# A change to a kernel

A Trainium2 kernel in raw Bass. Each change is traced through the code before it is run; then its result is given, and at the end why.

## The inputs

The reference program's inputs, by name, type and shape:

~~~text
x: float32 [32, 56, 128]
ctx_768: float32 [32, 1500, 96]
g_xattn: float32 [4]
g_ffn: float32 [4]
L0_xattn_Wq: float32 [128, 128]
L0_xattn_bq: float32 [128]
L0_xattn_Wk: float32 [96, 128]
L0_xattn_bk: float32 [128]
L0_xattn_Wv: float32 [96, 128]
L0_xattn_bv: float32 [128]
L0_xattn_Wo: float32 [128, 128]
L0_xattn_bo: float32 [128]
L0_xattn_ln_gamma: float32 [128]
L0_xattn_ln_beta: float32 [128]
L0_ffn_gate_w: float32 [128, 64]
L0_ffn_gate_b: float32 [64]
L0_ffn_w1: float32 [64, 128, 512]
L0_ffn_b1: float32 [64, 512]
L0_ffn_w2: float32 [64, 512, 128]
L0_ffn_b2: float32 [64, 128]
L1_xattn_Wq: float32 [128, 1024]
L1_xattn_Wk: float32 [96, 1024]
L1_xattn_Wv: float32 [96, 1024]
L1_xattn_Wo: float32 [1024, 128]
L1_xattn_bo: float32 [128]
L1_ffn_router_w: float32 [128, 16]
L1_ffn_wg_r: float32 [16, 128, 32]
L1_ffn_wu_r: float32 [16, 128, 32]
L1_ffn_wd_r: float32 [16, 32, 128]
L1_ffn_wg_s: float32 [2, 128, 64]
L1_ffn_wu_s: float32 [2, 128, 64]
L1_ffn_wd_s: float32 [2, 64, 128]
L2_xattn_W_d2v: float32 [128, 96]
L2_xattn_b_d2v: float32 [128]
L2_xattn_W_img: float32 [128, 128]
L2_xattn_b_img: float32 [128]
L2_xattn_W_txt: float32 [128, 128]
L2_xattn_b_txt: float32 [128]
L2_xattn_W_att0: float32 [64, 128]
L2_xattn_b_att0: float32 [64]
L2_xattn_W_att1: float32 [64, 128]
L2_xattn_b_att1: float32 [64]
L2_xattn_W_f1: float32 [512, 256]
L2_xattn_b_f1: float32 [512]
L2_xattn_W_f2: float32 [128, 512]
L2_xattn_b_f2: float32 [128]
L2_ffn_gate_w: float32 [128, 8]
L2_ffn_sw_gate: float32 [128, 128]
L2_ffn_sw_up: float32 [128, 128]
L2_ffn_sw_down: float32 [128, 128]
L2_ffn_ew_gate: float32 [8, 128, 128]
L2_ffn_ew_up: float32 [8, 128, 128]
L2_ffn_ew_down: float32 [8, 128, 128]
L3_xattn_Wq: float32 [128, 128]
L3_xattn_bq: float32 [128]
L3_xattn_Wk: float32 [96, 128]
L3_xattn_bk: float32 [128]
L3_xattn_Wv: float32 [96, 128]
L3_xattn_bv: float32 [128]
L3_xattn_Wo: float32 [128, 128]
L3_xattn_bo: float32 [128]
L3_ffn_w1: float32 [512, 128]
L3_ffn_b1: float32 [512]
L3_ffn_w2: float32 [128, 512]
L3_ffn_b2: float32 [128]
~~~

## The kernel

This version passes the check below. Parts that the changes do not touch are left out, as marked.

~~~python
from contextlib import ExitStack
import numpy as np
import concourse.bass as bass
from concourse import mybir
F32 = mybir.dt.float32
F32R = mybir.dt.float32r
BF16 = mybir.dt.bfloat16
I16 = mybir.dt.int16
I32 = mybir.dt.int32
U32 = mybir.dt.uint32
ALU = mybir.AluOpType
ACT = mybir.ActivationFunctionType
AX = mybir.AxisListType
B, NQ, D = 32, 56, 128
NK, DC = 1500, 96
T = B * NQ
# ... lines 17 to 19 left out
NT = T // TT
H = 16
HQ = H * NQ
HALF = HQ // 2
DH = 8
VW = 2 * (DH + 1)
KT, KP = 12, 125
# ... lines 27 to 33 left out
        self.sem = nc.alloc_semaphore(name)
# ... lines 35 to 39 left out
        self.nc, self.ctx, self.d, self.out = nc, ctx, d, out
        self.ps = ctx.enter_context(nc.psum_tensor("ps", [128, 8, 512], F32))
        self.xT = self.sb("xT", [D, T])
        self.xn = self.sb("xn", [D, T])
        self.OT = self.sb("OT", [D, T])
        self.J = self.sb("J", [128, 128])
        self.ones = self.sb("ones", [128, 128])
        self.ident = self.sb("ident", [128, 128])
# ... lines 48 to 53 left out
    def sb(self, name, shape, dt=F32, ctx=None):
        return (ctx or self.ctx).enter_context(self.nc.sbuf_tensor(name, shape, dt))
    def sig(self, name):
        s = Signal(self.nc, f"{name}_{self.part}")
        self.signals.append(s)
        return s
# ... lines 60 to 64 left out
                def _(pool):
                    nc.clear_and_free_semaphores([s.sem for s in old])
# ... lines 67 to 81 left out
        def link(ins):
            ins.then_inc(s.sem, 1)
            s.base += 1
            eng.wait_ge(s.sem, s.base)
# ... lines 86 to 90 left out
def v(core, name, p=128):
    n = VECS.index(name)
    return core.vec[0:p, n:n + 1]
# ... lines 94 to 99 left out
        def _(sp):
            sp.dma_start(core.xT[:, :], d["xT"]).then_inc(loaded.sem, 16)
            sp.dma_start(core.vec[:, :], d["vec"]).then_inc(loaded.sem, 16)
            sp.dma_start(g_in[:, :], d["gates"]).then_inc(loaded.sem, 16)
            sp.wait_ge(loaded.sem, 48)
        @block.scalar
        def _(act):
            act.wait_ge(loaded.sem, 48)
            nc.scalar.activation(core.tg[:, :], g_in[:, :], ACT.Tanh).then_inc(consts.sem, 1)
        @block.vector
        def _(dve):
            nc.vector.memset(core.J[:, :], 1.0 / D).then_inc(consts.sem, 1)
            nc.vector.memset(core.ones[:, :], 1.0).then_inc(consts.sem, 1)
            nc.vector.memset(core.eps[:, :], LN_EPS).then_inc(consts.sem, 1)
# ... lines 114 to 128 left out
def layer_norm(core, src, dst, tag, finish=None):
    nc, ps = core.nc, core.ps
# ... lines 131 to 138 left out
        def columns(c):
            return slice(c * CH, (c + 1) * CH)
# ... lines 141 to 156 left out
            def _(act):
                for c in range(NCH):
                    act.wait_ge(cen.sem, cen.at(c + 1))
                    nc.scalar.activation(x2[:, columns(c)], xc[:, columns(c)], ACT.Square).then_inc(sq.sem, 1)
                act.wait_ge(var.sem, var.at(1))
                nc.scalar.activation(sd[:, :], ps[:, 4, 0:CH], ACT.Sqrt, bias=core.eps[:, :]).then_inc(std.sem, 1)
# ... lines 163 to 183 left out
        def _(dve):
            link = core.linker(dve, "dve")
            link(nc.vector.scalar_tensor_tensor(out=core.xT[:, :], in0=src[:, :],
                                                scalar=core.tg[:, gate:gate + 1], in1=core.xT[:, :],
                                                op0=ALU.mult, op1=ALU.add))
# ... lines 189 to 199 left out
        projected, squared, reduced, maxed, summed, ones_row = (core.sig(f"cs_{n}") for n in (
            "projected", "squared", "reduced", "maxed", "summed", "ones_row"))
# ... lines 202 to 213 left out
            def _(pool):
                nc.gpsimd.memset(ct[DC:KA, :, :], 1.0).then_inc(ones_row.sem, 1)
# ... lines 216 to 275 left out
            def _(sp):
                sp.dma_start(wq[:, :], d["L0_Wq"]).then_inc(w_in.sem, 16)
# ... lines 278 to 314 left out
def attention(core, L, src, bo, scale=1.0, keep_max=True, clip=None, rk=None, dh=8, csum=None):
# ... lines 316 to 322 left out
    values = None
    if few:
        values = (core.sb(f"{L}_wve", [KA, H // 2 * VW], F32, outer),
                  core.sb(f"{L}_woe", [128, 4, D], F32, outer),
                  [core.sb(f"{L}_values{s}", [KP, KT, H // 2, 32], F32, outer) for s in range(2)])
# ... lines 328 to 347 left out
    nc, d, ps = core.nc, core.d, core.ps
# ... lines 349 to 367 left out
            def _(sp):
                for dst, name in loads:
                    sp.dma_start(dst, d[f"{L}_{name}"]).then_inc(w_in.sem, 16)
                sp.wait_ge(w_in.sem, nw)
# ... lines 372 to 405 left out
    nc, ps = core.nc, core.ps
# ... lines 407 to 460 left out
    nc, d, ps = core.nc, core.d, core.ps
    NPB = B // 2
# ... lines 463 to 466 left out
    S = {n: core.sig(f"{L}_{n}").sem for n in NAMES}
# ... lines 468 to 470 left out
        def sb(n, shape, dt=F32, c=ctx):
            return core.sb(f"{L}_{n}", shape, dt, c)
# ... lines 473 to 477 left out
            turn, rest = sb("turn", [D, D], c=c1), sb("q_rest", [D, T], c=c1)
# ... lines 479 to 509 left out
                def _(act):
                    act.wait_ge(S["q_turned"], 1)
# ... lines 512 to 528 left out
        P = sb("p", [KP, 2, HQ])
# ... lines 530 to 546 left out
        def columns(c):
            return slice(c * 500, (c + 1) * 500)
# ... lines 549 to 683 left out
                act.sem_inc(S["exped"], 2)
# ... lines 685 to 780 left out
def attend_half(core, tag, qp, N, bo, half, keep_max, clip, rk, ok, values, ctx):
    nc, d, ps = core.nc, core.d, core.ps
    S = core.attend
# ... lines 784 to 786 left out
    P = core.sb(f"{tag}_p", [KP, 2, HQ], F32, ctx)
# ... lines 788 to 804 left out
    if clip is not None:
        LB = [core.sb(f"{tag}_lb{s}", [KP, HQ], F32, ctx) for s in range(2)]
# ... lines 807 to 816 left out
    def query(i, s, a, rows):
        return qp[0:rows, bass.ds(2 * i + s, 1), a * HALF:(a + 1) * HALF].rearrange("p o n -> p (o n)")
    def pairs(eng, body, last=1):
# ... lines 820 to 932 left out
                mm.then_inc(S["projected"].sem, 1)
            def columns(t, j):
                return t.rearrange("p (s r j q) -> p (s r) j q", s=2, j=2, q=NQ)[:, :, j, :]
# ... lines 936 to 950 left out
                mm.then_inc(S["projected"].sem, 1)
# ... lines 952 to 983 left out
                mm.then_inc(S["scored"].sem, 1)
# ... lines 985 to 997 left out
                    mm.then_inc(S["weighed"].sem, 1)
# ... lines 999 to 1002 left out
                mm.then_inc(S["weighed"].sem, 1)
# ... lines 1004 to 1080 left out
            act.sem_inc(S["exped"].sem, 2)
# ... lines 1082 to 1111 left out
                                         scale=sc).then_inc(S["exped"].sem, 1)
# ... lines 1113 to 1117 left out
            dve.sem_inc(S["weighed"].sem, 2)
# ... lines 1119 to 1176 left out
            def copy_values(i, s, g):
                dve.wait_ge(*at("values_made", 8 * i + 4 * s + g + 1))
                w = H // 2 * VW
                nc.vector.tensor_copy(VS[s][:, 3 * g:3 * g + 3, :, 0:VW],
                                      ps[0:KP, 5, 0:3 * w].rearrange("p (t m c) -> p t m c", t=3, c=VW)
                                      ).then_inc(S["values_copied"].sem, 1)
# ... lines 1183 to 1251 left out
    S = {n: core.sig(f"{L}_{n}") for n in [*WIDE, "ones_set"]}
# ... lines 1253 to 1260 left out
    nc, d, ps = core.nc, core.d, core.ps
# ... lines 1262 to 1264 left out
    def sb(name, shape, dt=F32):
        return core.sb(f"{tag}_{name}", shape, dt, ctx)
# ... lines 1267 to 1273 left out
    P = sb("p", [KP, 2, HQ])
# ... lines 1275 to 1297 left out
    def pairs(eng, body, last=1):
# ... lines 1299 to 1410 left out
                mm.then_inc(S["projected"].sem, 1)
# ... lines 1412 to 1424 left out
                mm.then_inc(S["scored"].sem, 1)
# ... lines 1426 to 1434 left out
                mm.then_inc(S["weighed"].sem, 1)
# ... lines 1436 to 1467 left out
            act.sem_inc(S["exped"].sem, 2)
# ... lines 1469 to 1488 left out
                                         ).then_inc(S["exped"].sem, 1)
# ... lines 1490 to 1494 left out
            dve.sem_inc(S["weighed"].sem, 2)
# ... lines 1496 to 1528 left out
        self.turn, self.r = turn, r
# ... lines 1530 to 1547 left out
    nc, d, ps = core.nc, core.d, core.ps
    S = {n: core.sig(f"{L}_{n}").sem for n in CLIP_SIGNALS}
# ... lines 1550 to 1558 left out
    nc, d, ps = core.nc, core.d, core.ps
# ... lines 1560 to 1565 left out
            def _(sp):
                for dst, name in ((wva, "WvA"), (wo, "Wo")):
                    sp.dma_start(dst[:, :, :], d[f"{L}_{name}"]).then_inc(w_in.sem, 16)
                sp.wait_ge(w_in.sem, 32)
            @block.tensor
            def _(pe):
                pe.wait_ge(w_in.sem, 32)
                for h in range(H):
                    mm = nc.tensor.matmul(ps[0:KA, 4 + h // 4, h % 4 * D:(h % 4 + 1) * D], wva[:, h, :],
                                          wo[:, h, :], start=True, stop=True)
                mm.then_inc(made.sem, 1)
            @block.vector
            def _(dve):
                dve.wait_ge(made.sem, 1)
                for g in range(4):
                    nc.vector.tensor_copy(N[:, 4 * g:4 * g + 4, :].rearrange("p h n -> p (h n)"),
                                          ps[0:KA, 4 + g, :]).then_inc(copied.sem, 1)
def clipped_pass(core, L, S, src, bo, scale, clip, ok, ctx):
    nc, d, ps = core.nc, core.d, core.ps
    def sb(n, shape, dt=F32, c=ctx):
        return core.sb(f"{L}_{n}", shape, dt, c)
# ... lines 1587 to 1595 left out
    P = sb("p", [128, 2, HQ])
    LB = sb("lb", [128, 2, HQ])
# ... lines 1598 to 1612 left out
    def columns(c):
        return slice(c * 500, (c + 1) * 500)
# ... lines 1615 to 1809 left out
            def turn(b):
                pe.wait_ge(S["parts"], b.lin(8, 8))
                nc.tensor.transpose(ps[0:24, 5, 0:TT], ST[:, 0:24], core.ident[0:TT, 0:TT])
                nc.tensor.transpose(ps[0:8, 5, 128:128 + TT], ST[:, 24:32], core.ident[0:TT, 0:TT]
                                    ).then_inc(S["turned"], 1)
# ... lines 1815 to 1969 left out
            def copy_turned(b):
                act.wait_ge(S["turned"], b.lin(1, 1))
                nc.scalar.activation(LBT[:, :], ps[0:8, 5, 128:128 + TT], ACT.Copy)
                nc.scalar.activation(MT[:, :], ps[0:24, 5, 0:TT], ACT.Copy).then_inc(S["turn_copied"], 1)
# ... lines 1974 to 2096 left out
    nc, ps = core.nc, core.ps
# ... lines 2098 to 2135 left out
        link(nc.vector.scalar_tensor_tensor(out=V, in0=hot, scalar=-1e30, in1=V, op0=ALU.mult, op1=ALU.add))
# ... lines 2137 to 2140 left out
        self.turn, self.r = turn, r
# ... lines 2142 to 2161 left out
def experts0(core, gate):
    nc, d, ps = core.nc, core.d, core.ps
# ... lines 2164 to 2167 left out
    with ExitStack() as ctx:
        def sb(n, shape, dt=F32, c=ctx):
            return core.sb(f"moe_{n}", shape, dt, c)
# ... lines 2171 to 2182 left out
        with ExitStack() as c1:
            gw, gb = sb("gw", [D, E0], c=c1), sb("gb", [TT, E0], c=c1)
            xnn = sb("xnn", [TT, NT, D], c=c1)
            V, im, tmp, mask, cum = (sb(n, [TT, NT, E0], c=c1) for n in ("V", "im", "tmp", "mask", "cum"))
# ... lines 2187 to 2327 left out
                    def body(n):
                        if (n + NS).there():
                            sp.wait_ge(S["y_made"], n.lin(1, 1))
                            load_rows(n + NS)
                            load_weights(sp, (n + NS).lin(1, 0), n.r % NS)
# ... lines 2333 to 2437 left out
                    def body(n):
                        gelu(n)
                        if (n - 1).there():
                            store(n - 1)
# ... lines 2442 to 2445 left out
        with ExitStack() as c3:
            yr = [sb(f"yr{k}", [TT, NT, D], c=c3) for k in range(TOPK0)]
            S = {n: core.sig(f"moe_{n}").sem for n in ("gathered0", "gathered1", "gathered2", "mixed",
# ... lines 2449 to 2482 left out
def gated_experts(core, L, n_exp, n_chunk, eps, gate):
    nc, d, ps = core.nc, core.d, core.ps
    EA = n_exp + 1
    with ExitStack() as ctx:
        def sb(n, shape, dt=F32):
            return core.sb(f"{L}f_{n}", shape, dt, ctx)
# ... lines 2489 to 2491 left out
        V, im, tmp, hot0, hot1 = (sb(n, [TT, NT, n_exp]) for n in ("V", "im", "tmp", "hot0", "hot1"))
# ... lines 2493 to 2499 left out
        S = {n: core.sig(f"{L}f_{n}").sem for n in names}
# ... lines 2501 to 2503 left out
        with nc.Block() as block:
            @block.sync
            def _(sp):
                for dst, n in ((wr[:, :], "wr"), (ex[:, :, :], "ex"), (wg[:, :, :], "wg"),
                               (wu[:, :, :], "wu"), (wd[:, :, :], "wd")):
                    sp.dma_start(dst, d[f"{L}_{n}"]).then_inc(S["w_in"], 16)
                sp.wait_ge(S["w_in"], 80)
            @block.gpsimd
            def _(pool):
                nc.gpsimd.iota(imi[:, :], pattern=[[1, n_exp]], base=-n_exp,
                               channel_multiplier=0).then_inc(S["iota"], 1)
# ... lines 2515 to 2527 left out
            def _(act):
                act.wait_ge(S["shifted"], 1)
                nc.scalar.activation(V[:, :, :], V[:, :, :], ACT.Exp).then_inc(S["exped"], 1)
            @block.vector
            def _(dve):
# ... lines 2533 to 2538 left out
                nc.vector.tensor_tensor(V[:, :, :], lg, bc(mx[:, :]), ALU.subtract).then_inc(S["shifted"], 1)
                dve.wait_ge(S["exped"], 1)
# ... lines 2541 to 2559 left out
        feed_forward(core, S, n_chunk, (wg, wu, wd), (sg, t1, hh), gate, ex=ex, combT=combT)
def feed_forward(core, S, n_chunk, weights, bufs, gate, ex=None, combT=None, b1=None, b2=None):
    nc, ps = core.nc, core.ps
    wg, wu, wd = weights
    sg, t1, hh = bufs
    with nc.Block() as block:
# ... lines 2566 to 2593 left out
        def _(act):
            if wu is None:
                act.sem_inc(S["hidden"], 2)
            with act.Fori(0, NCH) as i:
                for c in range(n_chunk):
                    s = c % 2
                    act.wait_ge(S["lifted"], n_of(i, c) + 1)
                    if wu is None:
                        act.wait_ge(S["lowered"], free(i, c))
                        nc.scalar.activation(hh[:, s, :], ps[:, 3 * s, 0:CH], ACT.Gelu,
                                             bias=b1[c]).then_inc(S["hidden"], 1)
# ... lines 2605 to 2608 left out
        def _(dve):
            dve.sem_inc(S["lowered"], 2)
            dve.sem_inc(S["added"], 1)
            if wu is not None:
                dve.sem_inc(S["hidden"], 2)
# ... lines 2614 to 2634 left out
def binarized_mlp(core, gate):
    nc, d, ps = core.nc, core.d, core.ps
    with ExitStack() as ctx:
        def sb(n, shape):
            return core.sb(f"bin_{n}", shape, F32, ctx)
# ... lines 2640 to 2644 left out
        S = {n: core.sig(f"bin_{n}").sem for n in ("w_in", "signed", "binarized", "turned", "lifted",
                                                    "hidden", "lowered", "added", "biased2")}
        with nc.Block() as block:
            @block.sync
            def _(sp):
                sp.dma_start(w[:, 0:4, :], d["L3_w1"]).then_inc(S["w_in"], 16)
                sp.dma_start(w[:, 4:8, :], d["L3_w2"]).then_inc(S["w_in"], 16)
            @block.scalar
            def _(act):
                act.wait_ge(S["w_in"], 32)
                nc.scalar.activation(sgn[:, :, :], w[:, :, :], ACT.Sign).then_inc(S["signed"], 1)
            @block.vector
            def _(dve):
# ... lines 2658 to 2670 left out
                dve.wait_ge(S["turned"], 1)
                link(nc.vector.tensor_copy(wT[:, :, :].rearrange("p (a c) n -> p a (c n)", a=2), ps[:, 0:2, :]))
            @block.tensor
            def _(pe):
# ... lines 2675 to 2678 left out
                mm.then_inc(S["turned"], 1)
# ... lines 2680 to 2686 left out
class Bit:
    def __init__(self, core, ctx):
        self.core, self.ctx = core, ctx
# ... lines 2690 to 2696 left out
        self.turned, self.one, self.spread = (core.sig(f"bit_{n}") for n in ("turned", "one", "spread"))
    def weight(self, n):
        return list(BITS).index(n)
def quantize_weights(core, bit):
    nc, d, ps = core.nc, core.d, core.ps
    with ExitStack() as ctx:
# ... lines 2703 to 2705 left out
        hi = core.sb("bitw_hi", [128, 1024], F32, ctx)
        lo = core.sb("bitw_lo", [128, 1024], F32, ctx)
        w_in, summed, spread = (core.sig(f"bitw_{n}") for n in ("in", "summed", "spread"))
        with nc.Block() as block:
            @block.sync
            def _(sp):
                for n in BITS:
                    sp.dma_start(w[n][:, :, :], d[f"bit_{n}"]).then_inc(w_in.sem, 16)
            @block.tensor
            def _(pe):
                pe.wait_ge(summed.sem, 1)
                nc.tensor.matmul(ps[:, 0, 0:len(BITS)], core.ones[:, :], tot[:, :], start=True,
                                 stop=True).then_inc(spread.sem, 1)
            @block.vector
            def _(dve):
# ... lines 2721 to 2728 left out
                nc.vector.tensor_copy(hi[:, 0:1], tot[:, 0:1]).then_inc(summed.sem, 1)
# ... lines 2730 to 2742 left out
def input_scale(core, bit, col, p, k, weights):
    nc, ps = core.nc, core.ps
    with nc.Block() as block:
        @block.tensor
        def _(pe):
            nc.tensor.transpose(ps[0:1, 0, 0:p], col, core.ident[0:p, 0:p]).then_inc(bit.turned.sem, 1)
            pe.wait_ge(bit.one.sem, bit.one.at(1))
            nc.tensor.matmul(ps[:, 1, 0:1], core.ones[0:1, :], bit.small[0:1, 0:1], start=True,
                             stop=True).then_inc(bit.spread.sem, 1)
        @block.vector
        def _(dve):
            link = core.linker(dve, "dve")
            dve.wait_ge(bit.turned.sem, bit.turned.at(1))
# ... lines 2756 to 2767 left out
def image_pass(core, bit, V, n_in, k, w_in, w_out, amax, isum, last=False):
    nc, d, ps = core.nc, core.d, core.ps
    tag = f"img{k}"
    first = n_in == DC
    with ExitStack() as ctx:
# ... lines 2773 to 2777 left out
        S = {n: core.sig(f"{tag}_{n}").sem for n in ("y_in0", "y_in1", "valued", "scaled", "rounded",
                                                      "lifted", "kept", "absed", "maxed")}
        inv = bit.inv[0:n_in, k:k + 1]
        with nc.Block() as block:
# ... lines 2782 to 2794 left out
            def _(act):
                if not last:
                    act.sem_inc(S["kept"], 2)
                with act.Fori(0, B // 2) as i:
                    for s in range(2):
                        n = 2 * i + s
                        if not first:
                            act.wait_ge(S["scaled"], n + 1)
                            j = bit.weight(w_in)
                            nc.scalar.activation(Y[s][:, :], V[:, bass.ds(n * NK, NK)], ACT.Identity,
                                                 scale=bit.out[:, j:j + 1],
                                                 bias=v(core, w_in)).then_inc(S["valued"], 1)
                    for s in range(2):
                        n = 2 * i + s
                        if not last:
                            act.wait_ge(S["lifted"], n + 3)
                            o = ps[:, 4 * s:4 * s + 3, 0:500]
                            act.wait_ge(S["maxed"], n + 1)
                            j = bit.weight(w_out)
                            nc.scalar.activation(A[s][:, :].rearrange("p (a m) -> p a m", a=3), o, ACT.Abs,
                                                 scale=bit.out[:, j:j + 1], bias=v(core, w_out)
                                                 ).then_inc(S["absed"], 1)
                            sums = {} if isum is None else {"accum_out": isum[:, bass.ds(n, 1)]}
                            nc.scalar.activation(V[:, bass.ds(n * NK, NK)].rearrange("p (a m) -> p a m", a=3),
                                                 o, ACT.Copy, **sums).then_inc(S["kept"], 1)
            @block.vector
            def _(dve):
                link = core.linker(dve, "dve")
                dve.sem_inc(S["scaled"], 2)
                dve.sem_inc(S["rounded"], 2)
                dve.sem_inc(S["maxed"], 2)
                with dve.Fori(0, B // 2) as i:
# ... lines 2827 to 2843 left out
                    if not last:
                        for s in range(2):
                            n = 2 * i + s
                            dve.wait_ge(S["absed"], n + 1)
                            nc.vector.tensor_reduce(mx[:, bass.ds(n, 1)], A[s][:, :], AX.X,
                                                    ALU.max).then_inc(S["maxed"], 1)
                if not last:
                    dve.wait_ge(S["maxed"], B + 2)
                    link(nc.vector.tensor_reduce(amax[:, :], mx[:, :], AX.X, ALU.max))
            if not last:
                @block.tensor
                def _(pe):
                    pe.sem_inc(S["lifted"], 2)
                    with pe.Fori(0, B // 2) as i:
                        for s in range(2):
                            n = 2 * i + s
                            pe.wait_ge(S["rounded"], n + 3)
                            pe.wait_ge(S["kept"], n + 1)
                            for a in range(3):
# ... lines 2863 to 3026 stand in the diff
    link(nc.vector.tensor_scalar(dst, tmp, -MAGIC, None, ALU.add))
def bit_linear(core, bit, name, q, dst, relu, tag):
    nc, ps = core.nc, core.ps
    p, kt, outs = BITS[name]
    j = bit.weight(name)
    S = {n: core.sig(f"{tag}_{n}").sem for n in ("made", "copied")}
    no = outs // 128
    with nc.Block() as block:
# ... lines 3035 to 3046 left out
        def _(act):
            for o in range(no):
                bias = v(core, name if no == 1 else f"{name}_{o}")
                for c in range(NCH):
                    n = o * NCH + c
                    act.wait_ge(S["made"], n + 1)
                    nc.scalar.activation(dst[:, o, c * CH:(c + 1) * CH], ps[:, n % 8, 0:CH],
                                         ACT.Relu if relu else ACT.Identity, scale=bit.out[:, j:j + 1],
                                         bias=bias).then_inc(S["copied"], 1)
def bit_attention(core, amax):
    nc, ps = core.nc, core.ps
    with ExitStack() as ctx:
        bit = Bit(core, ctx)
        FU = core.sb("bit_fused", [D, 1, T], F32, ctx)
# ... lines 3061 to 3064 left out
        with ExitStack() as c1:
            V = core.sb("bit_V", [128, B * NK], I16, c1)
# ... lines 3067 to 3072 left out
            def with_block(f):
                with nc.Block() as block:
                    @block.vector
                    def _(dve):
                        f(core.linker(dve, "dve"))
            with ExitStack() as c2:
                tmp = core.sb("bit_tmp", [D, T], F32, c2)
                q = core.sb("bit_qx", [D, T], BF16, c2)
                tm = core.sb("bit_tm", [128, 1], F32, c2)
                with_block(lambda link: link(nc.vector.tensor_reduce(
                    tm[:, :], core.xn[:, :], AX.X, ALU.max, apply_absolute_value=True)))
                input_scale(core, bit, tm[:, :], 128, 3, ["txt"])
# ... lines 3085 to 3092 stand in the diff
            hh = core.sb("bit_hh", [D, 4, T], F32, c2)
            tm = core.sb("bit_tm2", [128, 4], F32, c2)
            j = bit.weight("img")
            def inputs(link):
                link(nc.vector.tensor_scalar(avg[:, :], isum[:, :], bit.out[:, j:j + 1], None, ALU.mult))
                link(nc.vector.tensor_scalar(avg[:, :], avg[:, :], 1.0 / NK, v(core, "img"), ALU.mult, ALU.add))
                link(nc.vector.tensor_reduce(tm[:, 0:1], FU[:, 0, :], AX.X, ALU.max, apply_absolute_value=True))
                link(nc.vector.tensor_reduce(tm[:, 1:2], avg[:, :], AX.X, ALU.max, apply_absolute_value=True))
                link(nc.vector.tensor_tensor(tm[:, 2:3], tm[:, 0:1], tm[:, 1:2], ALU.max))
            def rounded(link):
                quantized(core, bit, link, qf[:, 0, :], FU[:, 0, :], 4, tmp[:, 0, :])
# ... lines 3104 to 3118 left out
        core = Core(nc, ctx, d, out)
# ... lines 3120 to 3131 left out
                def _(dve):
                    link = core.linker(dve, "dve")
                    link(nc.vector.tensor_tensor(core.OT[:, :], core.OT[:, :], qp[:, :], ALU.add))
# ... lines 3135 to 3169 left out
        def _(sp):
            sp.dma_start(core.out, core.xT[:, :]).then_inc(stored.sem, 16)
            sp.wait_ge(stored.sem, 16)
def arrange(a):
# ... lines 3174 to 3177 left out
    ctx = f["ctx_768"]
    keys = ctx.reshape(B, KP, KT, DC)
# ... lines 3180 to 3182 left out
    cols = {"L0_bq": f["L0_xattn_bq"], "L0_bo": f["L0_xattn_bo"], "L0_g": f["L0_xattn_ln_gamma"],
# ... lines 3184 to 3188 left out
        cols[n] = np.concatenate([f[f"L2_xattn_b_{n}"]] * 2)
# ... lines 3190 to 3247 left out
    r["L1_wu"] = np.concatenate([up(f[p + "wu_r"]), up(f[p + "wu_s"])], 1).reshape(D, 5, 128)
    r["L1_wd"] = rows(np.concatenate([f[p + "wd_r"].reshape(-1, D), f[p + "wd_s"].reshape(-1, D)], 0))
# ... lines 3250 to 3252 left out
    r["L2_wg"] = np.concatenate([up(f[p + "ew_gate"]), f[p + "sw_gate"]], 1).reshape(D, 9, 128)
    r["L2_wu"] = np.concatenate([up(f[p + "ew_up"]), f[p + "sw_up"]], 1).reshape(D, 9, 128)
    r["L2_wd"] = rows(np.concatenate([f[p + "ew_down"].reshape(-1, D), f[p + "sw_down"]], 0))
    p = "L2_xattn_"
    for n, (rows_, kt, o) in BITS.items():
# ... lines 3258 to 3264 stand in the diff
    return r
def kernel(**inputs):
    import concourse.bacc as _bacc
    from concourse.bass_utils import run_bass_kernel_spmd as _run
    nc = _bacc.Bacc("TRN2", target_bir_lowering=False, num_devices=1)
    arrays, d = {}, {}
    for name, a in arrange(inputs).items():
        a = np.ascontiguousarray(a)
# ... lines 3273 to 3278 left out
~~~

## The check

Each version is built for the chip and then run in the instruction-level simulator with its race detector on. The run must end, and the outputs must be finite and agree with the reference within bounds. A version can fail by a data race, a semaphore race, a deadlock, NaN or inf, wrong values, a read of memory that it has not written, or a refusal by the build. The simulator fills memory that was never written with NaN and refuses most reads of bytes that still belong to an earlier tile.

## Change 1, to the kernel above

~~~diff
--- before.py
+++ after.py
@@ -2863,164 +2863,293 @@
                                 mm = nc.tensor.matmul(ps[:, 4 * s + a, 0:500], bit.q[w_out][:, 0, :],
                                                       Q[s][:, a * 500:(a + 1) * 500], start=True, stop=True)
                             mm.then_inc(S["lifted"], 1)
-def bit_attend(core, bit, V, FU, which):
+ATTENDS = ("att0", "att1")
+NPB = B // 2
+def attend_order():
+    order = [(0, 0), (0, 1), (0, 2)]
+    for i in range(NPB):
+        order.append((1, i))
+        if i + 3 < NPB:
+            order.append((0, i + 3))
+    return order
+def bit_attend(core, bit, V, FU):
     nc, d, ps = core.nc, core.d, core.ps
-    tag = f"bat{which}"
-    w = bit.weight(which)
-    W = bit.q[which][:, 0, :]
-    sc = bit.out[:, w:w + 1]
-    NPB = B // 2
+    order = attend_order()
+    NJ, place = len(order), {t: j for j, t in enumerate(order)}
+    AHEAD = 4
     with ExitStack() as ctx:
-        FB = core.sb(f"{tag}_fb", [D, 128], F32, ctx)
-        KTs = core.sb(f"{tag}_kt", [D, 2, NK], F32, ctx)
-        KV = [core.sb(f"{tag}_kv{p}", [KP, 2, KT, D], F32, ctx) for p in range(2)]
-        brow = core.sb(f"{tag}_brow", [KP, D], F32, ctx)
-        P = core.sb(f"{tag}_p", [128, NK], F32, ctx)
-        PT = core.sb(f"{tag}_pt", [KP, KT, 128], F32, ctx)
-        OS = core.sb(f"{tag}_os", [128, D], F32, ctx)
-        sm = core.sb(f"{tag}_sm", [128, 4], F32, ctx)
-        S = {n: core.sig(f"{tag}_{n}").sem for n in
-             ("row_in", "fb_ready", "k_made", "kv_made", "kt_copied", "kv_copied", "scored", "max_taken",
-              "maxed", "exped", "inverted", "turned", "pt_copied", "weighed", "o_scaled", "o_turned",
-              "fused")}
-        def all_pairs(eng, body):
-            with eng.Fori(0, NPB // 2 - 1) as i2:
-                for p in range(2):
-                    body(2 * i2 + p, p, True)
-            for p in range(2):
-                body(NPB - 2 + p, p, p == 0)
+        identb = core.sb("bat_ident", [128, 128], BF16, ctx)
+        Wf = core.sb("bat_w", [128, 2, D], F32, ctx)
+        WT = core.sb("bat_wt", [D, 2, 128], F32, ctx)
+        cs = core.sb("bat_cs", [128, 2, 4], F32, ctx)
+        FB = [core.sb(f"bat_fb{p}", [128, 3, 2, 64], BF16, ctx) for p in range(2)]
+        QW = core.sb("bat_qw", [128, 2, NQ], F32, ctx)
+        rest = core.sb("bat_rest", [128, 2, NQ], F32, ctx)
+        VT = [core.sb(f"bat_vt{p}", [KP, 2, KT, D], F32, ctx) for p in range(4)]
+        P = core.sb("bat_p", [128, NK], F32, ctx)
+        PT = core.sb("bat_pt", [KP, KT, 128], F32, ctx)
+        OS = core.sb("bat_os", [128, D], F32, ctx)
+        OT = core.sb("bat_ot", [D, 2, 64], F32, ctx)
+        add = core.sb("bat_add", [D, 2 * NQ], F32, ctx)
+        sm = core.sb("bat_sm", [128, 2, 4], F32, ctx)
+        S = {n: core.sig(f"bat_{n}").sem for n in
+             ("ready", "padded", "w_turned", "wt_copied", "q_made", "q_copied", "hi_made", "hi_off",
+              "mid_made", "parts_ready", "scored", "max_taken", "maxed", "exped", "inverted", "turned",
+              "pt_copied", "v_turned", "vt_copied", "weighed", "o_scaled", "o_turned", "ot_copied",
+              "projected", "add_made", "fused")}
+        def columns(i):
+            return FU[:, 2 * i * NQ:2 * (i + 1) * NQ]
         with nc.Block() as block:
-            @block.sync
-            def _(sp):
-                sp.dma_start(brow[:, :], d[f"bit_row_{which}"]).then_inc(S["row_in"], 16)
-                sp.wait_ge(S["row_in"], 16)
+            @block.tensor
+            def _(pe):
+                def query(j):
+                    a, i = order[j]
+                    if j >= 1:
+                        pe.wait_ge(S["q_copied"], j)
+                    if j >= 3:
+                        pe.wait_ge(S["add_made"], j - 2)
+                    if a == 1:
+                        pe.wait_ge(S["fused"], place[0, i] + 1)
+                    nc.tensor.matmul(ps[:, 7, 0:2 * NQ], WT[:, a, :], columns(i), start=True,
+                                     stop=True).then_inc(S["q_made"], 1)
+                def scores(j):
+                    i = order[j][1]
+                    pe.wait_ge(S["parts_ready"], j + 1)
+                    if j >= 1:
+                        pe.wait_ge(S["exped"], j)
+                    for c in range(3):
+                        for m in range(3):
+                            for s in range(2):
+                                lo = (2 * i + s) * NK + c * 500
+                                mm = nc.tensor.matmul(ps[64 * s:64 * s + 64, c, 0:500], FB[j % 2][:, m, s, :],
+                                                      V[:, lo:lo + 500], start=(m == 0), stop=(m == 2))
+                    mm.then_inc(S["scored"], 1)
+                def turn(j, g):
+                    if g == 0:
+                        pe.wait_ge(S["exped"], j + 1)
+                        if j >= 1:
+                            pe.wait_ge(S["pt_copied"], 3 * j)
+                    elif g == 1:
+                        pe.wait_ge(S["vt_copied"], 2 * min(j + AHEAD - 1, B - 1) + 1)
+                    else:
+                        pe.wait_ge(S["pt_copied"], 3 * j + 1)
+                    for t in range(4 * g, 4 * g + 4):
+                        mm = nc.tensor.transpose(ps[0:KP, 3 + g % 2, (t % 4) * 128:(t % 4 + 1) * 128],
+                                                 P[:, t * KP:(t + 1) * KP], core.ident[:, :])
+                    mm.then_inc(S["turned"], 1)
+                def values(b, tiles, bank):
+                    for t in tiles:
+                        lo = b * NK + t * KP
+                        at = ps[0:KP, bank, :].bitcast(BF16)
+                        mm = nc.tensor.transpose(at[:, (t % 8) * 128:(t % 8 + 1) * 128],
+                                                 V[:, lo:lo + KP], identb[:, :])
+                    mm.then_inc(S["v_turned"], 1)
+                def values_first(b):
+                    if b >= 1:
+                        pe.wait_ge(S["vt_copied"], 2 * b - 1)
+                    values(b, range(8), 4)
+                def values_last(b):
+                    if b >= 1:
+                        pe.wait_ge(S["vt_copied"], 2 * b)
+                    values(b, range(8, KT), 6)
+                def turn_out(j):
+                    pe.wait_ge(S["o_scaled"], j + 1)
+                    pe.wait_ge(S["q_copied"], min(j + 3, NJ))
+                    nc.tensor.transpose(ps[:, 7, 0:128], OS[:, :], core.ident[:, :]).then_inc(S["o_turned"], 1)
+                def project(j):
+                    pe.wait_ge(S["ot_copied"], j + 1)
+                    nc.tensor.matmul(ps[:, 7, 0:2 * NQ], Wf[:, order[j][0], :], OT[:, :, 0:NQ], start=True,
+                                     stop=True).then_inc(S["projected"], 1)
+                def weigh(j):
+                    i = order[j][1]
+                    pe.wait_ge(S["vt_copied"], 4 * i + 4)
+                    pe.wait_ge(S["pt_copied"], 3 * j + 2)
+                    if j >= 1:
+                        pe.wait_ge(S["o_scaled"], j)
+                    for t in range(KT):
+                        if t == 8:
+                            pe.wait_ge(S["pt_copied"], 3 * j + 3)
+                        for s in range(2):
+                            mm = nc.tensor.matmul(ps[64 * s:64 * s + 64, 5, 0:D],
+                                                  PT[:, t, 64 * s:64 * s + 64], VT[i % 4][:, s, t, :],
+                                                  start=(t == 0), stop=(t == KT - 1))
+                    mm.then_inc(S["weighed"], 1)
+                pe.wait_ge(S["ready"], 1)
+                for a, which in enumerate(ATTENDS):
+                    at = ps[:, 7, :].bitcast(BF16)
+                    mm = nc.tensor.transpose(at[:, a * 128:(a + 1) * 128], bit.q[which][:, 0, :], identb[:, :])
+                mm.then_inc(S["w_turned"], 1)
+                values_first(0)
+                values_last(0)
+                pe.wait_ge(S["wt_copied"], 1)
+                query(0)
+                values_first(1)
+                values_last(1)
+                query(1)
+                scores(0)
+                for b in range(2, AHEAD):
+                    values_first(b)
+                    values_last(b)
+                for j in range(NJ):
+                    turn(j, 0)
+                    turn(j, 1)
+                    if j + 1 < NJ:
+                        scores(j + 1)
+                    turn(j, 2)
+                    if j >= 1:
+                        turn_out(j - 1)
+                    b = j + AHEAD
+                    if b < B:
+                        pe.wait_ge(S["pt_copied"], 3 * j + 2)
+                        values_first(b)
+                    if j >= 1:
+                        project(j - 1)
+                    if b < B:
+                        values_last(b)
+                    weigh(j)
+                    if j + 2 < NJ:
+                        query(j + 2)
+                turn_out(NJ - 1)
+                project(NJ - 1)
+            @block.scalar
+            def _(act):
+                def copy_query(j):
+                    act.wait_ge(S["q_made"], j + 1)
+                    if j >= 1:
+                        act.wait_ge(S["parts_ready"], j)
+                    nc.scalar.activation(QW[:, :, :].rearrange("p s q -> p (s q)"), ps[:, 7, 0:2 * NQ],
+                                         ACT.Copy).then_inc(S["q_copied"], 1)
+                def copy_values(b, lo, hi, bank):
+                    k = b // 2
+                    act.wait_ge(S["v_turned"], 2 * b + (1 if lo == 0 else 2))
+                    if k >= 4:
+                        act.wait_ge(S["weighed"], place[1, k - 4] + 1)
+                    nc.scalar.activation(VT[k % 4][:, b % 2, lo:hi, :].rearrange("p t n -> p (t n)"),
+                                         ps[0:KP, bank, :].bitcast(BF16)[:, 0:(hi - lo) * 128],
+                                         ACT.Copy).then_inc(S["vt_copied"], 1)
+                def exponential(j):
+                    act.wait_ge(S["maxed"], j + 1)
+                    if j >= 1:
+                        act.wait_ge(S["turned"], 3 * j)
+                    a, c = order[j][0], j % 2
+                    nc.scalar.activation(P[:, :].rearrange("p (a m) -> p a m", a=3), ps[:, 0:3, 0:500],
+                                         ACT.Exp, bias=sm[:, c, 0:1], scale=cs[:, a, 0:1],
+                                         accum_out=sm[:, c, 1:2]).then_inc(S["exped"], 1)
+                def copy_out(j):
+                    act.wait_ge(S["o_turned"], j + 1)
+                    nc.scalar.activation(OT[:, :, :].rearrange("p s q -> p (s q)"), ps[:, 7, 0:128],
+                                         ACT.Copy).then_inc(S["ot_copied"], 1)
+                def make_add(j):
+                    a = order[j][0]
+                    act.wait_ge(S["projected"], j + 1)
+                    if j >= 1:
+                        act.wait_ge(S["fused"], j)
+                    nc.scalar.activation(add[:, :], ps[:, 7, 0:2 * NQ], ACT.Identity, scale=cs[:, a, 2:3],
+                                         bias=cs[:, a, 3:4]).then_inc(S["add_made"], 1)
+                copy_values(0, 0, 8, 4)
+                copy_values(0, 8, KT, 6)
+                copy_query(0)
+                copy_values(1, 0, 8, 4)
+                copy_values(1, 8, KT, 6)
+                copy_query(1)
+                for b in range(2, AHEAD):
+                    copy_values(b, 0, 8, 4)
+                    copy_values(b, 8, KT, 6)
+                    if b == 2:
+                        exponential(0)
+                for j in range(NJ):
+                    if j >= 1:
+                        copy_out(j - 1)
+                    b = j + AHEAD
+                    if b < B:
+                        copy_values(b, 0, 8, 4)
+                    if j >= 1:
+                        make_add(j - 1)
+                    if j + 1 < NJ:
+                        exponential(j + 1)
+                    if b < B:
+                        copy_values(b, 8, KT, 6)
+                    if j + 2 < NJ:
+                        copy_query(j + 2)
+                copy_out(NJ - 1)
+                make_add(NJ - 1)
+            @block.vector
+            def _(dve):
+                link = core.linker(dve, "dve")
+                nc.vector.tensor_copy(identb[:, :], core.ident[:, :]).then_inc(S["ready"], 1)
+                for a, which in enumerate(ATTENDS):
+                    w = bit.weight(which)
+                    link(nc.vector.tensor_copy(Wf[:, a, :], bit.q[which][:, 0, :]))
+                    link(nc.vector.tensor_scalar(cs[:, a, 0:1], bit.out[:, w:w + 1], float(D) ** -0.5, None,
+                                                 ALU.mult))
+                    link(nc.vector.tensor_scalar(cs[:, a, 1:2], cs[:, a, 0:1], -1.0, None, ALU.mult))
+                    link(nc.vector.tensor_scalar(cs[:, a, 2:3], bit.out[:, w:w + 1], 0.1, None, ALU.mult))
+                    link(nc.vector.tensor_scalar(cs[:, a, 3:4], v(core, which), 0.1, None, ALU.mult))
+                dve.wait_ge(S["w_turned"], 1)
+                nc.vector.tensor_copy(WT[:, :, :].rearrange("p a n -> p (a n)"),
+                                      ps[:, 7, :].bitcast(BF16)[:, 0:256]).then_inc(S["wt_copied"], 1)
+                def maximum(j):
+                    a, c = order[j][0], j % 2
+                    dve.wait_ge(S["scored"], j + 1)
+                    nc.vector.tensor_reduce(sm[:, c, 2:3], ps[:, 0:3, 0:500], AX.XY, ALU.max
+                                            ).then_inc(S["max_taken"], 1)
+                    dve.wait_ge(S["max_taken"], j + 1)
+                    nc.vector.tensor_scalar(sm[:, c, 0:1], sm[:, c, 2:3], cs[:, a, 1:2], None,
+                                            ALU.mult).then_inc(S["maxed"], 1)
+                def copy_turned(j, g):
+                    dve.wait_ge(S["turned"], 3 * j + g + 1)
+                    if j >= 1 and g == 0:
+                        dve.wait_ge(S["weighed"], j)
+                    nc.vector.tensor_copy(PT[:, 4 * g:4 * g + 4, :].rearrange("p t n -> p (t n)"),
+                                          ps[0:KP, 3 + g % 2, :]).then_inc(S["pt_copied"], 1)
+                maximum(0)
+                for j in range(NJ):
+                    copy_turned(j, 0)
+                    copy_turned(j, 1)
+                    if j + 1 < NJ:
+                        maximum(j + 1)
+                    copy_turned(j, 2)
+                    c = j % 2
+                    dve.wait_ge(S["exped"], j + 1)
+                    nc.vector.reciprocal(sm[:, c, 3:4], sm[:, c, 1:2]).then_inc(S["inverted"], 1)
+                    dve.wait_ge(S["inverted"], j + 1)
+                    dve.wait_ge(S["weighed"], j + 1)
+                    if j >= 1:
+                        dve.wait_ge(S["o_turned"], j)
+                    nc.vector.tensor_scalar(OS[:, :], ps[:, 5, 0:D], sm[:, c, 3:4], None, ALU.mult
+                                            ).then_inc(S["o_scaled"], 1)
             @block.gpsimd
             def _(pool):
-                nc.gpsimd.memset(FB[:, :], 0.0).then_inc(S["fb_ready"], 1)
-                pool.wait_ge(S["fb_ready"], 1)
-                with pool.Fori(0, NPB) as i:
-                    pool.wait_ge(S["scored"], i + 1)
-                    for s in range(2):
-                        nc.gpsimd.tensor_copy(FB[:, 64 * s:64 * s + NQ], FU[:, bass.ds((2 * i + s) * NQ, NQ)]
-                                              ).then_inc(S["fb_ready"], 1)
-            @block.tensor
-            def _(pe):
-                def keys(i, s):
-                    pe.wait_ge(S["kv_copied"], 2 * i + s + 1)
-                    for a in range(3):
-                        mm = nc.tensor.matmul(ps[:, 3 + a, 0:500], W,
-                                              V[:, bass.ds((2 * i + s) * NK + a * 500, 500)],
-                                              start=True, stop=True)
-                    mm.then_inc(S["k_made"], 1)
-                def keys_by_row(i, s):
-                    pe.wait_ge(S["kt_copied"], 2 * i + s + 1)
-                    for t in range(KT):
-                        mm = nc.tensor.matmul(ps[0:KP, 3 + t // 4, (t % 4) * D:(t % 4 + 1) * D],
-                                              V[:, bass.ds((2 * i + s) * NK + t * KP, KP)], W,
-                                              start=True, stop=True)
-                    mm.then_inc(S["kv_made"], 1)
-                def turn(i, g):
-                    for t in range(4 * g, 4 * g + 4):
-                        mm = nc.tensor.transpose(ps[0:KP, 6 + g % 2, (t % 4) * 128:(t % 4 + 1) * 128],
-                                                 P[:, t * KP:(t + 1) * KP], core.ident[:, :])
-                    mm.then_inc(S["turned"], 1)
-                def body(i, p, nxt):
-                    pe.wait_ge(S["kt_copied"], 2 * i + 2)
-                    pe.wait_ge(S["fb_ready"], 2 * i + 3)
-                    pe.wait_ge(S["exped"], i + 1)
-                    for a in range(3):
-                        for s in range(2):
-                            mm = nc.tensor.matmul(ps[64 * s:64 * s + 64, a, 0:500], FB[:, 64 * s:64 * s + 64],
-                                                  KTs[:, s, a * 500:(a + 1) * 500], start=True, stop=True)
-                    mm.then_inc(S["scored"], 1)
-                    if nxt:
-                        keys(i + 1, 0)
-                        keys_by_row(i + 1, 0)
-                    pe.wait_ge(S["exped"], i + 2)
-                    pe.wait_ge(S["fused"], i + 1)
-                    turn(i, 0)
-                    turn(i, 1)
-                    if nxt:
-                        keys(i + 1, 1)
-                    pe.wait_ge(S["pt_copied"], 3 * i + 1)
-                    turn(i, 2)
-                    pe.wait_ge(S["pt_copied"], 3 * i + 3)
-                    pe.wait_ge(S["kv_copied"], 2 * i + 3)
-                    for t in range(KT):
-                        for s in range(2):
-                            mm = nc.tensor.matmul(ps[64 * s:64 * s + 64, 7, 0:D],
-                                                  PT[:, t, 64 * s:64 * s + 64], KV[p][:, s, t, :],
-                                                  start=(t == 0), stop=(t == KT - 1))
-                    mm.then_inc(S["weighed"], 1)
-                    if nxt:
-                        keys_by_row(i + 1, 1)
-                    pe.wait_ge(S["o_scaled"], i + 1)
-                    nc.tensor.transpose(ps[:, 6, 0:128], OS[:, :], core.ident[:, :]).then_inc(S["o_turned"], 1)
-                for s in range(2):
-                    keys(0, s)
-                    keys_by_row(0, s)
-                all_pairs(pe, body)
-            @block.scalar
-            def _(act):
-                act.sem_inc(S["exped"], 1)
-                def copy_keys(i, s):
-                    act.wait_ge(S["k_made"], 2 * i + s + 1)
-                    nc.scalar.activation(KTs[:, s, :].rearrange("p (a m) -> p a m", a=3),
-                                         ps[:, 3:6, 0:500], ACT.Identity, scale=sc,
-                                         bias=v(core, which)).then_inc(S["kt_copied"], 1)
-                def body(i, p, nxt):
-                    if nxt:
-                        copy_keys(i + 1, 0)
-                    act.wait_ge(S["maxed"], i + 1)
-                    nc.scalar.activation(P[:, :].rearrange("p (a m) -> p a m", a=3), ps[:, 0:3, 0:500],
-                                         ACT.Exp, bias=sm[:, 0:1], scale=float(D) ** -0.5,
-                                         accum_out=sm[:, 1:2]).then_inc(S["exped"], 1)
-                    if nxt:
-                        copy_keys(i + 1, 1)
-                for s in range(2):
-                    copy_keys(0, s)
-                all_pairs(act, body)
-            @block.vector
-            def _(dve):
-                dve.sem_inc(S["kv_copied"], 1)
-                dve.sem_inc(S["scored"], 1)
-                dve.sem_inc(S["fused"], 1)
-                dve.wait_ge(S["row_in"], 16)
-                def copy_keys_by_row(i, p, s):
-                    dve.wait_ge(S["kv_made"], 2 * i + s + 1)
-                    nc.vector.scalar_tensor_tensor(
-                        out=KV[p][:, s, :, :], in0=ps[0:KP, 3:6, :].rearrange("p b (t n) -> p (b t) n", n=D),
-                        scalar=sc[0:KP, :], in1=brow[:, :].unsqueeze(1).to_broadcast([KP, KT, D]),
-                        op0=ALU.mult, op1=ALU.add).then_inc(S["kv_copied"], 1)
-                def body(i, p, nxt):
-                    dve.wait_ge(S["scored"], i + 2)
-                    nc.vector.tensor_reduce(sm[:, 2:3], ps[:, 0:3, 0:500], AX.XY, ALU.max
-                                            ).then_inc(S["max_taken"], 1)
-                    dve.wait_ge(S["max_taken"], i + 1)
-                    nc.vector.tensor_scalar(sm[:, 0:1], sm[:, 2:3], -float(D) ** -0.5, None,
-                                            ALU.mult).then_inc(S["maxed"], 1)
-                    if nxt:
-                        copy_keys_by_row(i + 1, 1 - p, 0)
-                    dve.wait_ge(S["exped"], i + 2)
-                    nc.vector.reciprocal(sm[:, 3:4], sm[:, 1:2]).then_inc(S["inverted"], 1)
-                    for g in range(3):
-                        dve.wait_ge(S["turned"], 3 * i + g + 1)
-                        nc.vector.tensor_copy(PT[:, 4 * g:4 * g + 4, :].rearrange("p t n -> p (t n)"),
-                                              ps[0:KP, 6 + g % 2, :]).then_inc(S["pt_copied"], 1)
-                    dve.wait_ge(S["inverted"], i + 1)
-                    dve.wait_ge(S["weighed"], i + 1)
-                    nc.vector.tensor_scalar(OS[:, :], ps[:, 7, 0:D], sm[:, 3:4], None, ALU.mult
-                                            ).then_inc(S["o_scaled"], 1)
-                    if nxt:
-                        copy_keys_by_row(i + 1, 1 - p, 1)
-                    dve.wait_ge(S["o_turned"], i + 1)
-                    f = FU[:, bass.ds(2 * i * NQ, 2 * NQ)].rearrange("p (s q) -> p s q", s=2)
-                    nc.vector.scalar_tensor_tensor(
-                        out=f, in0=ps[:, 6, 0:128].rearrange("p (s q) -> p s q", s=2)[:, :, 0:NQ],
-                        scalar=0.1, in1=f, op0=ALU.mult, op1=ALU.add).then_inc(S["fused"], 1)
-                for s in range(2):
-                    copy_keys_by_row(0, 0, s)
-                all_pairs(dve, body)
+                for p in range(2):
+                    nc.gpsimd.memset(FB[p][:, :, :, :], 0.0).then_inc(S["padded"], 1)
+                pool.wait_ge(S["padded"], 2)
+                def parts(j):
+                    f = FB[j % 2]
+                    pool.wait_ge(S["q_copied"], j + 1)
+                    if j >= 2:
+                        pool.wait_ge(S["scored"], j - 1)
+                    nc.gpsimd.tensor_copy(f[:, 0, :, 0:NQ], QW[:, :, :]).then_inc(S["hi_made"], 1)
+                    pool.wait_ge(S["hi_made"], j + 1)
+                    nc.gpsimd.tensor_tensor(rest[:, :, :], QW[:, :, :], f[:, 0, :, 0:NQ],
+                                            ALU.subtract).then_inc(S["hi_off"], 1)
+                    pool.wait_ge(S["hi_off"], j + 1)
+                    nc.gpsimd.tensor_copy(f[:, 1, :, 0:NQ], rest[:, :, :]).then_inc(S["mid_made"], 1)
+                    pool.wait_ge(S["mid_made"], j + 1)
+                    nc.gpsimd.tensor_tensor(f[:, 2, :, 0:NQ], rest[:, :, :], f[:, 1, :, 0:NQ],
+                                            ALU.subtract).then_inc(S["parts_ready"], 1)
+                def fuse(j):
+                    i = order[j][1]
+                    pool.wait_ge(S["add_made"], j + 1)
+                    nc.gpsimd.tensor_tensor(columns(i), columns(i), add[:, :], ALU.add
+                                            ).then_inc(S["fused"], 1)
+                parts(0)
+                parts(1)
+                for j in range(NJ):
+                    if j >= 1:
+                        fuse(j - 1)
+                    if j + 2 < NJ:
+                        parts(j + 2)
+                fuse(NJ - 1)
 def quantized(core, bit, link, dst, src, k, tmp, p=128):
     nc = core.nc
     link(nc.vector.tensor_scalar(tmp, src, bit.inv[0:p, k:k + 1], MAGIC, ALU.mult, ALU.add))
@@ -3085,8 +3214,7 @@
                 with_block(lambda link: quantized(core, bit, link, q[:, :], core.xn[:, :], 3, tmp[:, :]))
                 bit_linear(core, bit, "txt", [q], FU, False, "btxt")
             Vb = V[:, :].bitcast(BF16)
-            for which in ("att0", "att1"):
-                bit_attend(core, bit, Vb, FU[:, 0, :], which)
+            bit_attend(core, bit, Vb, FU[:, 0, :])
         with ExitStack() as c2:
             tmp = core.sb("bit_tmp2", [D, 4, T], F32, c2)
             qf = core.sb("bit_qf", [D, 4, T], BF16, c2)
@@ -3258,7 +3386,6 @@
         w = f[f"{p}W_{n}"].T
         if n.startswith("att"):
             w = np.concatenate([w, w], 1)
-            r[f"bit_row_{n}"] = np.broadcast_to(cols[n], (KP, D))
         r[f"bit_{n}"] = w.reshape(kt, rows_, o).transpose(1, 0, 2)
     r["L3_w1"] = f["L3_ffn_w1"].reshape(4, 128, D).transpose(1, 0, 2)
     r["L3_w2"] = f["L3_ffn_w2"].reshape(D, 4, 128)
~~~

### Trace

1. Hunks in order.
- Hunk 1 replaces `bit_attend(core, bit, V, FU, which)` by one `bit_attend(core, bit, V, FU)`. It walks 32 jobs from `attend_order()`, fully unrolled. Banks: 0-2 scores, 3 and 4 turned P, 4 and 6 value transposes, 5 weighed sums, 7 query, OS transpose, projection and weight transpose. New buffers: `identb`, `Wf`, `WT`, `cs`, `FB[2]`, `QW`, `rest`, `VT[4]`, `P`, `PT`, `OS`, `OT`, `add`, `sm`. There are 26 semaphores.
- Hunk 2 makes one call.
- Hunk 3 drops the `bit_row_*` array, whose only printed reader (`brow`) is removed too.

2. Order. It is (0,0),(0,1),(0,2),(1,0),(0,3),(1,1),(0,4),…,(1,12),(0,15),(1,13),(1,14),(1,15). NJ = 32 = B. For i≥3, place[0,i]=2i-2; place[1,i]=3+2i for i≤12; (1,13)=29, (1,14)=30, (1,15)=31.

3. Does the space fit? Bytes per partition: VT 4·2·12·128·4 = 49152; P 6000; PT 6144; identb 256; Wf 1024; WT 1024; cs 32; FB 2·768 = 1536; QW and rest 448 each; OS 512; OT 512; add 448; sm 32. Sum 67568. Removed: fb 512, KTs 12000, KV 2·12288 = 24576, brow 512, P 6000, PT 6144, OS 512, sm 16: 50272. Growth is about 17 KiB. V is 32·1500·2 = 96000, FU 7168, and xT, xn, OT 3·7168 = 21504. With J, ones and ident (1536) the named total is 193776 against about 208 KiB, leaving about 19,000. `bit.q` weights, `vec`, `tg` and lines 3061 to 3072 are partly unseen, so the total cannot be formed. Weights in BF16 are probably a few KiB (128-wide att and txt, larger fused ones).

4. Operand dtypes. V is BF16 through `bitcast`, FB is BF16, and both are matmul operands. `WT` and `FU` are F32, as are `Wf` and `OT`. BF16 transposes write BF16 into PSUM through `bitcast(BF16)`; the PSUM page lets transposes write the input dtype, and the even unit-step runs land aligned. `bit.q[which]` goes to matmuls against BF16 V in the old code, and is likely BF16. Bank 4 as BF16 is [125,1024], and 8 tiles of 128 fill it. Values_last uses t%8 = 0..3, so columns 0-511, read as `0:512`. Fine.

5. Shape of the transposes: V[:, lo:lo+125] of [128,125] gives [125,128]; P[:,125] likewise. OS [128,128] to ps[:,7,0:128].

6. Mathematics. With K = sc·WᵀV + b, the score is FUᵀK = sc·(W·FU)ᵀV plus a term constant per query, which softmax drops. QW = matmul(WT, FU) = WTᵀ·FU = W·FU, as wanted. `cs[0]`=sc/√D, `cs[1]`=-sc/√D; max times a negative scale is correct while sc is positive, as a weight-times-input scale is. Output: 0.1·(sc·Wᵀ·O + b) = `cs[2]`·proj + `cs[3]`. Wf as lhsT gives WᵀO. V is integral BF16, and softmax weights sum to 1, so the bias adds once. Three BF16 parts of QW restore 24 bits. The W for the att names is `np.concatenate([w, w], 1)`, so shape and rows per batch: is one half of the input per partition row involved? The old code used the same W with V over 128 partitions, and `bit.q[which][:,0,:]` is [128,128], so the algebra is the same.

7. FB pads: columns 56-63 are zero, so their P rows are exp(0)=1 at max 0 and finite. OT columns 56-63 are excluded by `OT[:, :, 0:NQ]`.

8. Prologue on PE: `ready` is from identb; `w_turned` follows into bank 7. Is `bit.q` ready? It was made in an earlier block. values_first(0) writes bank 4, values_last(0) bank 6. query(0) after `wt_copied` 1, so bank 7 is free. values_first(1) waits vt_copied 1; values_last(1) waits 2. query(1) waits q_copied 1. scores(0) waits parts_ready 1. ACT runs copy 0a, 0b, query 0, 1a, 1b, query 1 (`parts_ready` 1), 2a, 2b, exponential(0), 3a, 3b. PE: scores(0), then b=2 and b=3: values_first(3) waits vt_copied 5, values_last(3) waits 6. Exponential(0) waits `maxed` 1 from DVE maximum(0), needing scored 1. It runs.

9. DVE's `cs` writes go through `link`, which waits its own semaphore. ACT reads `cs` after `maxed`, ordered. `core.ident` comes from an earlier block.

10. Main, j=0. turn(0,0) waits exped 1 and writes bank 3; turn(0,1) waits vt_copied 2·min(3,31)+1 = 7, so values_first(3) has been copied out of bank 4. scores(1) waits parts_ready 2, exped 1; banks 0-2 were read by exponential(0) and, before it, maximum(0). turn(0,2) waits pt_copied 1. Bank 4: values_first(4) waits pt_copied 2, so turn(0,1) was copied, and vt_copied 7. values_last(4) waits vt_copied 8. weigh(0) waits vt_copied 4, pt_copied 2, then 3. query(2) waits q_copied 2.

11. ACT, j=0: copy_values(4,0), exponential(1) waits maxed 2 and turned 3·1; copy_values(4,8), for which k=2, no weigh wait. copy_query(2) waits q_made 3 and parts_ready 2. DVE: copy_turned(0,0), (0,1), maximum(1), copy_turned(0,2), exped 1, weighed 1. PE reaches scores(1) before turn(0,2), and DVE's maximum(1) precedes copy_turned(0,2). No cycle.

12. j=1 on PE: turn(1,0) waits exped 2, pt_copied 3. turn(1,1) waits vt_copied 2·4+1 = 9. scores(2) waits parts_ready 3: pool parts(2) comes after fuse(0), which waits add_made 1, which needs project(0), issued by PE only after scores(2) in job 1. Question: is the pool order really fuse(0) before parts(2)? Pool loop: j=0 has no fuse and runs parts(2); j=1 runs fuse(0), then parts(3). So parts(2) comes first, and scores(2) proceeds.

13. turn(1,2) waits pt_copied 4. turn_out(0) waits o_scaled 1, and q_copied min(3,32)=3, so bank 7's query(2) has been copied. ACT j=1: copy_out(0), copy_values(5,0), make_add(0), exponential(2), copy_values(5,8), copy_query(3). PE: values_first(5), project(0) waits ot_copied 1, values_last(5), weigh(1), query(3): q_copied 3, add_made 3-2 = 1. It is (1,0), so fused ≥ place[0,0]+1 = 1. fuse(0) by pool after add_made 1. Fine. Bank 7: query(3) after add_made 1, so make_add(0) has read it.

14. Does fused cover each batch? For job (1,i), i≥3, at j=2i+3: needs fused 2i-1, and fuse(2i-2) happens in pool trip 2i-1. PE issues query(2i+3) at trip 2i+1, having issued project(2i). Earlier, project(2i-2) occurred in trip 2i-1. Met. For i=13: job 29 needs place[0,13]+1=25; job 31 (i=15) needs 29, query(31) issued in trip 29 after project(28). Fuse(28) needs add_made 29, available. For i=1: job 5 needs fused 2, query(5) in trip 3 after project(2). i=2: job 7 needs 3. Good.

15. The columns of FU: fuse of (0,i) writes columns read by query (0,i), already finished because add_made follows. query (1,i) reads are before fuse of (1,i). Different i are disjoint.

16. VT slots: k=b//2, slot k%4. ACT copy_values(b) for k≥4 waits weighed place[1,k-4]+1. At b=8, k=4: weighed place[1,0]+1 = 4, i.e. weigh(3). copy_values(8,0) is at ACT trip j=4, after weigh(3) in PE trip 3. At b=10, j=6, k=5: place[1,1]=5, weighed 6, from trip 5. b=12, j=8: place[1,2]=7, weighed 8. b=30, j=26, k=15: place[1,11]=25, weighed 26. All come from the previous trip; no cycle. Earlier reads of the slot by (0,k-4) are issued earlier and finish in PE order.

17. Are the values loaded when needed? weigh(j) of (0,i) needs vt_copied 4i+4, i.e. b=2i+1. (0,2) at j=2: needs 12, b=5; PE's trip 2 has made b=6. (0,3) at j=4: 16, b=7, made at trip 3. (0,4) at j=6: b=9, made at trip 5. (0,15), j=28: b=31, made at trip 27. Met. Slot i%4 is still i's until weighed place[1,i].

18. Count at turn(j,1): vt_copied 2·min(j+3,31)+1; the latest values_first is b=j+3, count 2(j+3)+1. Does it free bank 4 without blocking? ACT trip j-1 copies it before exponential(j). At trip 28 on: 63, satisfied. Bank 4 between copies is ordered both ways.

19. turn(j,2) writes bank 3 after pt_copied 3j+1. turn(j,0) writes bank 3 after pt_copied 3j. weigh waits 3j+2 for groups 0 and 1, 3j+3 for group 2. PT overwritten by copy_turned(j,0) after weighed j; groups 1, 2 follow in DVE order. Fine.

20. Bank 5: weigh(j) after o_scaled j; DVE reads after weighed. OS is overwritten after o_turned j: turn_out(j-1) is in PE trip j. `sm`: column slots c alternate; exponential(j+1) writes the other slot. maximum(j+2) writes sm[c,2] and sm[c,0]: sm[c,0] was read by exponential(j), ended by `exped`; sm[c,1] is rewritten by exponential(j+2) after maxed j+3, whose increment follows the reciprocal and o_scaled on DVE's queue. Does that order the reads? maxed(j+2) is issued after DVE waited `inverted` j+1, and o_scaled(j) precedes it; sm[c,3] is rewritten by DVE reciprocal(j+2), a same-engine write after read, with o_scaled known through PE's weigh(j+1) before `weighed` j+2. Closed.

21. P overwritten by exponential(j+1) after turned 3(j+1). In the code, exponential(j) waits turned 3j. Closed.

22. QW: copy_query(j) waits parts_ready j, the last Pool read. Reads of QW by hi_made and hi_off precede through waits. FB[j%2] rewritten after scored j-1, i.e. scores(j-2). `rest` is rewritten after parts_ready of the previous j? Pool's tensor_tensor for `rest` at j+1 has hi_made j+2 behind it on the same engine, each core on its own partitions; last reader parts_ready j. copy_query(j+1) waits parts_ready j+1 before q_copied j+2, so parts(j+1) starts after it. Closed.

23. OT overwritten by copy_out(j) after o_turned j+1, issued after project(j-1), whose matmul finishes in PE order; ACT's make_add(j-1) waited projected j anyway. `add` waits fused j. Bank 7 writers: turn_out(j-1) waits q_copied j+2, project after ot_copied, query(j+2) after add_made j and q_copied j+2. The last query: turn_out(31) waits q_copied 32; project(30) was in trip 31, but does turn_out(31) wait add_made 31? PE's turn_out(31) waits only o_scaled 32 and q_copied 32. make_add(30) reads bank 7 on ACT after projected 31. o_scaled 32 requires weigh(31), which PE issues after project(30), without any wait on add_made 31. So does anything order ACT's bank 7 read before the transpose?

24. Same question one trip earlier: turn_out(30) in trip 31, after project(29) in trip 30; query(32) is absent, so no add_made 30 wait there. But turn(31,0) waits exped 32, and exponential(31) is issued on ACT in trip 30 after make_add(29), a strict FIFO; completion of make_add(29) precedes in-order completion only if ACT completes in order. For turn_out(31): ACT trip 31 runs copy_out(30), make_add(30), with no exponential(32) after. DVE o_scaled 32 depends on exped 32, turned 96 and weighed 32, none passing through make_add(30). `fused` 31 has no PE waiter. So there is no semaphore path from make_add(30) to the transpose of turn_out(31).

25. In ordinary trips the guard is query's `add_made` j-2: query(j+2) waits add_made j, covering make_add(j-1). It vanishes at trips 30 and 31. The transpose writes ps[:,7,0:128] while the Identity reads ps[:,7,0:112]: same bank, same bytes. In time, weigh(31) has 24 matmuls and the OS scaling between, so make_add(30) likely ends first, yet a happens-before detector does not credit time.

26. Semaphore races: each has a single incrementing engine. `hi_made` and the others count in order. None found.

27. Weighing. Deadlock, values and space closed as far as printed; the unseen SBUF remainder is a minor risk. The forecast is a data race on PSUM bank 7 at the tail: `make_add(30)` read against the `turn_out(NJ - 1)` write, with `turn_out(30)` resting only on ACT queue order. It is structural, on every schedule, if the detector judges by ordering.

Verdict before the run: it fails with a data race (chance of passing: 22 in 100).

### Result

The version failed with a data race.

~~~text
PsumBankConflict: PSUM bank conflict (core 0): PE WRITE(ps) and the earlier Activation READ(ps) both use PSUM bank 7, partitions 0-31, and nothing orders them: the earlier instruction is Activation instruction #1699 and engine PE is only synchronized with Activation instructions through #1698.
Prior Instruction I-14297 : ACT Activation wait:S[bat_fused_5]>=30 out=[dt.float32@bat_add_set:[[112, 128], [1, 112]]] in=[dt.float32@ps_set+3584:[[4096, 128], [1, 112]], dt.float32@bat_cs_set+7:[[8, 128], [1, 1]], dt.float32@bat_cs_set+6:[[8, 128], [1, 1]], 0] func=ActivationFunctionType.Identity  update:S[bat_add_made_5]++1
Current Instruction I-13773 :  PE Matmult wait:S[bat_q_copied_5]>=32 out=[dt.float32@ps_set+3584:[[4096, 128], [1, 128]]] in=[dt.float32@ident_set:[[128, 128], [1, 128]], dt.float32@bat_os_set:[[128, 128], [1, 128]]] start_tensor_calc=True stop_tensor_calc=True is_transpose=True tile_size=(128, 128) tile_position=(0, 0)  update:S[bat_o_turned_5]++1
~~~

## Trying a fix

Steps 23 and 24 found this fault. Activation #1699, waiting `bat_fused_5` >= 30, is `make_add(30)` reading bank 7; the PE transpose is `turn_out(31)`, and PE knows Activation only through #1698, `copy_out(30)`. `turn_out(j)` must itself wait for `add_made` j, covering every trip.

~~~diff
--- before.py
+++ after.py
@@ -2956,4 +2956,6 @@
                     pe.wait_ge(S["o_scaled"], j + 1)
                     pe.wait_ge(S["q_copied"], min(j + 3, NJ))
+                    if j >= 1:
+                        pe.wait_ge(S["add_made"], j)
                     nc.tensor.transpose(ps[:, 7, 0:128], OS[:, :], core.ident[:, :]).then_inc(S["o_turned"], 1)
                 def project(j):
~~~

`add_made` reaches j when `make_add(j - 1)` has read bank 7, so the transpose is ordered behind it. No cycle arises: PE issued `project(j - 1)` earlier, and `make_add(30)` needs only `projected` 31 and `fused` 30, from `fuse(29)`. Earlier trips already meet the count through `query(j + 2)`. The conflict lies in the last job, so little schedule stays untested; the output comparison after it is the main remaining risk. Chance of passing: 88 in 100.

The patched version passed the check.

The run confirms that the added wait on `add_made` closes the reported pair and passes the check; the patched version was not run on a chip. It cures the fault and gives up no part of the change.

The forecast's "Earlier trips already meet the count through `query(j + 2)`" fails for `turn_out(30)`: there is no query(32), and that transpose had only `exped` 32 behind it. Its wait for 30 was not tested alone.

## Why change 1 failed

A PE write into a PSUM bank has to be ordered, directly or through other waits, after the last read by another engine in the same bank and 32-partition quadrant. Before the change, `pe.wait_ge(S["fused"], i + 1)` stood before `turn(i, 0)` and ordered the Vector engine's read of bank 6 ahead of the next write.

The Trainium skill's PSUM page says that a TensorE write and a ScalarE read in one bank and quadrant at once raise `PSUM_COLLISION` and spoil the read. A chip is harmed only if they overlap or the transpose lands first; `weigh(31)` and the scaling of OS lie between, so that is unlikely.

The trace in hindsight. The forecast before the change's run was right. Steps 23 and 24 decided it, and step 25 names where the `add_made` guard is lost.

Step 24's doubt about `turn_out(30)` is likely settled for the checker: it counts ACT by instruction number, `exped` 32 comes after `make_add(29)`, and that earlier pair was not reported. The patched version gives it `add_made` 30 as well. The space total in step 3, the weight layout in step 6 and the source of `core.ident` in step 9 rested on left-out lines; the patched version shares them and passed.

To carry over. When a pipelined loop reuses one PSUM bank and a write relies on a wait made by a later job's instruction, run the last trips by hand, where that instruction is skipped, and check that some chain of waits still orders the write after the bank's last reader.
